# A change to a kernel

A Trainium2 kernel in Tile. Each change is traced through the code before it is run; then its result is given, and at the end why.

## The inputs

From the reference program:

~~~python
kernel_name = 'mk_sandwich_d1_jaxref_r4_2120cc'
_drawn_inputs = setup_inputs
def setup_inputs(seed: int=0):
    np.random.seed(seed)
    _w = jnp.asarray
    def _L0_attn_setup():
        import jax, jax.numpy as jnp
        import numpy as np
        DIM = 512
        HIDDEN = 1024
        BATCH = 4
        SEQ = 512
        key = jax.random.key(seed)
        ks = jax.random.split(key, 4)
        scale_in = 1.0 / np.sqrt(DIM)
        scale_out = 1.0 / np.sqrt(HIDDEN)
        return {'x': jax.random.normal(ks[0], (BATCH, SEQ, DIM), dtype=jnp.float32), 'W_in': jax.random.normal(ks[1], (HIDDEN, DIM), dtype=jnp.float32) * scale_in, 'b_in': jnp.zeros((HIDDEN,), dtype=jnp.float32), 'W_out': jax.random.normal(ks[2], (DIM, HIDDEN), dtype=jnp.float32) * scale_out, 'b_out': jnp.zeros((DIM,), dtype=jnp.float32), 'gamma': jnp.ones((HIDDEN,), dtype=jnp.float32), 'beta': jnp.zeros((HIDDEN,), dtype=jnp.float32)}
    _L0_attn_in = _L0_attn_setup()
    def _L0_ffn_setup():
        import jax, jax.numpy as jnp
        import numpy as np
        B, S, H, I = (1, 64, 512, 1536)
        def _quantized_matmul(x, w, scale):
            wq = w.astype(jnp.float8_e4m3fn).astype(x.dtype)
            y = jnp.einsum('bsi,io->bso', x, wq)
            return y * scale
        key = jax.random.key(seed)
        ks = jax.random.split(key, 7)
        return {'x': jax.random.normal(ks[0], (B, S, H), dtype=jnp.float32), 'gate_w': jax.random.normal(ks[1], (H, I), dtype=jnp.float32) * 0.02, 'up_w': jax.random.normal(ks[2], (H, I), dtype=jnp.float32) * 0.02, 'down_w': jax.random.normal(ks[3], (I, H), dtype=jnp.float32) * 0.02, 'gate_scale': jax.random.uniform(ks[4], (I,), dtype=jnp.float32, minval=0.5, maxval=1.5), 'up_scale': jax.random.uniform(ks[5], (I,), dtype=jnp.float32, minval=0.5, maxval=1.5), 'down_scale': jax.random.uniform(ks[6], (H,), dtype=jnp.float32, minval=0.5, maxval=1.5)}
    _L0_ffn_in = _L0_ffn_setup()
    _d = {'L0_attn_x': _L0_attn_in['x'], 'L0_attn_W_in': _L0_attn_in['W_in'], 'L0_attn_b_in': _L0_attn_in['b_in'], 'L0_attn_W_out': _L0_attn_in['W_out'], 'L0_attn_b_out': _L0_attn_in['b_out'], 'L0_attn_gamma': _L0_attn_in['gamma'], 'L0_attn_beta': _L0_attn_in['beta'], 'L0_ffn_gate_w': _L0_ffn_in['gate_w'], 'L0_ffn_up_w': _L0_ffn_in['up_w'], 'L0_ffn_down_w': _L0_ffn_in['down_w'], 'L0_ffn_gate_scale': _L0_ffn_in['gate_scale'], 'L0_ffn_up_scale': _L0_ffn_in['up_scale'], 'L0_ffn_down_scale': _L0_ffn_in['down_scale']}
    _x0 = _d['L0_attn_x']
    _d['L0_attn_x'] = jax.random.normal(jax.random.fold_in(jax.random.key(seed), 1), (2, 1024, 512), dtype=_x0.dtype)
    del _x0
    return _d
def setup_inputs(seed=0):
    import zlib
    import numpy as np
    out = dict(_drawn_inputs(seed))
    spreads = {'L0_attn_b_in': (0.0, 0.1),
     'L0_attn_b_out': (0.0, 0.1),
     'L0_attn_gamma': (1.0, 0.2),
     'L0_attn_beta': (0.0, 0.1)}
    factors = {}
    for name, (base, spread) in spreads.items():
        noise = np.random.default_rng([zlib.crc32(name.encode()), seed]).standard_normal(out[name].shape)
        drawn = base * np.exp(spread * noise) if base else spread * noise
        out[name] = jnp.asarray(drawn.astype(out[name].dtype))
    for name, factor in factors.items():
        out[name] = (out[name] * factor).astype(out[name].dtype)
    return out
~~~

## The kernel

This version passes the check below.

~~~python
from contextlib import ExitStack
from itertools import islice
import concourse.bass as bass
import concourse.tile as tile
from concourse import mybir
from concourse._compat import with_exitstack
from concourse.masks import make_identity
F32 = mybir.dt.float32
F32R = mybir.dt.float32r
F8 = mybir.dt.float8e4
I32 = mybir.dt.int32
AF = mybir.ActivationFunctionType
ALU = mybir.AluOpType
AX = mybir.AxisListType
PSUM = bass.MemoryType.PSUM
P = 128
EPS = 1e-5
EXP_MASK = 0x7F800000
HALF_BIT = 0x00400000
MAGIC_MIN = 1.5 * 2.0**14
F8_OVER = 1.58e33
G = 8
WARM = 80
@with_exitstack
def segmented(
    ctx: ExitStack,
    tc: tile.TileContext,
    x: bass.AP,
    w_in: bass.AP,
    w_out: bass.AP,
    per_hidden: bass.AP,
    per_ffn: bass.AP,
    b_out: bass.AP,
    down_scale: bass.AP,
    gate_w: bass.AP,
    up_w: bass.AP,
    down_w: bass.AP,
    out: bass.AP,
    flag: bass.AP,
    pool,
):
    nc = tc.nc
    B, S, D = x.shape
    H = w_in.shape[1]
    I = gate_w.shape[1]
    ND, NH, NI = D // P, H // P, I // P
    L = S // G
    GB = G * B
    WG = G - 1
    TT = P // GB
    K = 2 * TT
    N = K * GB
    NB = L // K
    def halved(k):
        return k < 2
    def tokens(t, i):
        k, j = divmod(i, 2)
        if halved(k):
            return t.rearrange("b (g s) d -> s (b g) d", g=G)[i * TT : (i + 1) * TT]
        return t[j].rearrange("(g s) d -> s g d", g=G)[k * K : (k + 1) * K]
    const = ctx.enter_context(tc.tile_pool(name="const", bufs=1))
    weights = ctx.enter_context(tc.tile_pool(name="weights", bufs=1))
    states = ctx.enter_context(tc.tile_pool(name="states", bufs=1))
    small = ctx.enter_context(tc.tile_pool(name="small", bufs=4))
    dram = ctx.enter_context(tc.tile_pool(name="dram", bufs=2, space=bass.MemoryType.DRAM))
    ps_t = ctx.enter_context(tc.tile_pool(name="ps_t", bufs=1, space=PSUM))
    ps_y = ctx.enter_context(tc.tile_pool(name="ps_y", bufs=2, space=PSUM))
    ps_d = ctx.enter_context(tc.tile_pool(name="ps_d", bufs=2, space=PSUM))
    ps_g = ctx.enter_context(tc.tile_pool(name="ps_g", bufs=3, space=PSUM))
    gate_sb = weights.tile([P, ND, I], F32R, name="gate_sb")
    up_sb = weights.tile([P, ND, I], F32R, name="up_sb")
    down_sb = weights.tile([P, NI, D], F32R, name="down_sb")
    wout_sb = weights.tile([P, NH, D], F32, name="wout_sb")
    const.tile([P, 8], F32, name="pad")
    hid = const.tile([P, 3, NH], F32, name="hid")
    ident = const.tile([P, P], F32, name="ident")
    mhalf = const.tile([P, 1], F32, name="mhalf")
    bias_u = const.tile([P, NH], F32, name="bias_u")
    coef = const.tile([P, NH, B, G], F32, name="coef")
    coefw = const.tile([P, NH, B, WG], F32, name="coefw")
    ones = const.tile([P, 1], F32, name="ones")
    idle = const.tile([P, N], mybir.dt.bfloat16, name="idle")
    ffs = const.tile([P, 2, NI], F32, name="ffs")
    bout_bc = const.tile([P, D], F32, name="bout_bc")
    dsc_bc = const.tile([P, D], F32, name="dsc_bc")
    W_PIECE = 768
    pieces = [
        t.rearrange("p c n -> p (c n)")[:, i : i + W_PIECE]
        for t in (gate_sb, up_sb, down_sb)
        for i in range(0, ND * I, W_PIECE)
    ]
    n_sums = len(pieces)
    sums = const.tile([P, n_sums], F32, name="sums")
    def constants():
        make_identity(nc, ident)
        nc.gpsimd.memset(mhalf, -0.5)
    def constants_hid():
        nc.vector.tensor_tensor(bias_u, hid[:, 0, :], hid[:, 1, :], ALU.add)
        for c in (coef, coefw):
            c = c.rearrange("p h b g -> p h (b g)")
            nc.vector.tensor_copy(c, hid[:, 2, :].unsqueeze(2).broadcast_to(c.shape))
    def stats(src):
        st = small.tile([P, nc.vector.BN_STATS_DIM], F32, tag="st", name="st")
        nc.vector.bn_stats(st, src)
        return mean_rstd(st)
    def mean_rstd(st):
        mv = small.tile([P, nc.vector.BN_AGGR_DIM], F32, tag="mv", name="mv", bufs=8)
        nc.vector.bn_aggr(mv, st)
        var = small.tile([P, 1], F32, tag="var", name="var")
        nc.gpsimd.tensor_scalar(var, mv[:, 1:2], EPS, 1.0, ALU.add, ALU.mult)
        rstd = small.tile([P, 1], F32, tag="rstd", name="rstd", bufs=8)
        nc.gpsimd.tensor_tensor(rstd, var, mhalf, ALU.pow)
        return mv[:, 0:1], rstd
    def transposed(pt, src):
        for dc in range(ND):
            nc.tensor.transpose(pt[:, dc, :], src[:, dc * P : (dc + 1) * P], ident)
    us = {}
    def at_step(k, t):
        return us[k][:, :, t] if halved(k) else us[k][:, :, :, t]
    def of_tile(i, hc):
        k, j = divmod(i, 2)
        if halved(k):
            return us[k][:, hc, j * TT : (j + 1) * TT].rearrange("p t b g -> p (t b g)")
        return us[k][:, hc, j].rearrange("p t g -> p (t g)")
    early = ExitStack()
    win_p = early.enter_context(tc.tile_pool(name="win_p", bufs=1))
    xp = early.enter_context(tc.tile_pool(name="xp", bufs=4))
    xw = early.enter_context(tc.tile_pool(name="xw", bufs=2))
    wst = early.enter_context(tc.tile_pool(name="wst", bufs=3))
    first = NB - WARM // K
    order = list(range(first, NB)) + list(range(first))
    held = {}
    win_sb = win_p.tile([P, ND, H], F32, name="win_sb")
    def load_x(n, j, queues=(nc.sync,)):
        i = 2 * order[n] + j
        x_t = held["x", n, j] = xp.tile([P, D], F32, tag="x", name=f"x_{i}")
        w = D // len(queues)
        for h, queue in enumerate(queues):
            at = slice(h * w, (h + 1) * w)
            queue.dma_start(out=x_t[:, at], in_=tokens(x, i)[:, :, at])
    def load_win(i):
        at = slice(i * H // 4, (i + 1) * H // 4)
        nc.sync.dma_start(out=win_sb[:, :, at], in_=w_in.rearrange("(c p) n -> p c n", p=P)[:, :, at])
    todo = []
    for dst, src in ((gate_sb, gate_w), (up_sb, up_w)):
        todo += [(dst, src, a, k, I // 3) for a in range(ND) for k in range(3)]
    todo += [(down_sb, down_w, a, 0, D) for a in range(NI)]
    n_quant = len(todo)
    def load_w(i):
        dst, src, a, k, w = todo[i]
        held["ws", i] = wst.tile([P, w], F32, tag="ws", name="ws")
        nc.sync.dma_start(out=held["ws", i], in_=src[a * P : (a + 1) * P, k * w : (k + 1) * w])
    def quant(i):
        q = held["q", i] = wst.tile([P, todo[i][4]], F8, tag="q", name="q")
        nc.scalar.activation(q, held["ws", i], AF.Copy, saturate=False)
    def expand(i, scalar=False):
        dst, _, a, k, w = todo[i]
        dst = dst[:, a, k * w : (k + 1) * w]
        if scalar:
            nc.scalar.copy(dst, held["q", i])
        else:
            nc.vector.tensor_copy(dst, held["q", i])
    HD = D // 2
    def stat(n, j, h):
        if h == 0:
            held["st", n, j] = small.tile([P, 2, nc.vector.BN_STATS_DIM], F32, tag="st2", name=f"st_{n}_{j}")
        st = held["st", n, j]
        nc.vector.bn_stats(st[:, h, :], held["x", n, j][:, h * HD : (h + 1) * HD])
        if h == 1:
            held["mr", n, j] = mean_rstd(st)
    def stat_x(n, j):
        held["mr", n, j] = stats(held["x", n, j])
    def norm(n, j, h):
        m, r = held["mr", n, j]
        xt = held["x", n, j][:, h * HD : (h + 1) * HD]
        nc.vector.tensor_scalar(xt, xt, m, r, ALU.subtract, ALU.mult)
    def trans_x(n, j):
        banks = ((ps_y, "py"), (ps_d, "pd"))
        if n == 0:
            pts = [pool.tile([P, ND // 2, P], F32, tag=tag, name=f"px_{n}_{j}_{tag}") for pool, tag in banks]
        else:
            pool, tag = banks[j]
            pt = pool.tile([P, ND, P], F32, tag=tag, name=f"px_{n}_{j}")
            pts = [pt[:, 0 : ND // 2], pt[:, ND // 2 : ND]]
        held["px", n, j] = pts
        for dc in range(ND):
            src = held["x", n, j][:, dc * P : (dc + 1) * P]
            nc.tensor.transpose(pts[2 * dc // ND][:, dc % (ND // 2), :], src, ident)
        if j == 0:
            held["xT", n] = [xw.tile([P, ND // 2, N], F32, tag=f"xT_{h}", name=f"xT_{n}_{h}") for h in range(2)]
    def copy_x(n, j, h, scalar=False):
        copy = nc.scalar.copy if scalar else nc.vector.tensor_copy
        copy(held["xT", n][h][:, :, j * P : (j + 1) * P], held["px", n, j][h])
    Q = 32
    PE_TURNS = 2
    def states_of(n):
        k = order[n]
        if k not in us:
            us[k] = states.tile([P, NH, K, B, G] if halved(k) else [P, NH, B, K, G], F32, name=f"us_{n}")
        return us[k]
    def norm_x(n, j):
        m, r = held["mr", n, j]
        xt = held["x", n, j]
        nc.vector.tensor_scalar(xt, xt, m, r, ALU.subtract, ALU.mult)
    def turn_x(n, j):
        room = states_of(n).rearrange("p a b c d -> p (a b c d)")[:, 0 : 2 * D]
        squares = held["sq", n] = room.rearrange("p (a c n) -> p a c n", a=P // Q, c=ND)
        nc.vector.transpose(
            squares[:, :, :, j * Q : (j + 1) * Q].rearrange("p a c n -> p c a n"),
            held["x", n, j].rearrange("p (c a n) -> p c a n", c=ND, a=P // Q),
        )
    def put_x(n):
        d = held["xd", n] = dram.tile([P // Q, Q, P // Q, 2 * P], F32, tag="xd", name=f"xd_{n}")
        for t in range(P // Q):
            nc.sync.dma_start(
                out=d[:, :, t].rearrange("a q x -> q a x"),
                in_=held["sq", n][t * Q : (t + 1) * Q].rearrange("q a c n -> q a (c n)"),
            )
    def get_x(n):
        held["xT", n] = []
        for h in range(2):
            xT = xw.tile([P, P // Q, ND // 2, 2 * Q], F32, tag=f"xT_{h}", name=f"xT_{n}_{h}")
            nc.sync.dma_start(
                out=xT.rearrange("p t c n -> p t (c n)"),
                in_=held["xd", n][:, :, :, h * P : (h + 1) * P].rearrange("a q t x -> (a q) t x"),
            )
            held["xT", n].append(xT)
    def mm_u(n, hc):
        states_of(n)
        pu = held["u", n, hc] = ps_g.tile([P, 2, N], F32, tag="pg", name=f"pu_{n}_{hc}")
        for dc in range(ND):
            if n < PE_TURNS:
                dst, rhs = pu[:, 0, :], held["xT", n][2 * dc // ND][:, dc % (ND // 2), :]
            else:
                dst, rhs = pu[:, 0, :].rearrange("p (t m) -> p t m", t=P // Q), held["xT", n][2 * dc // ND][:, :, dc % (ND // 2), :]
            nc.tensor.matmul(
                dst,
                lhsT=win_sb[:, dc, hc * P : (hc + 1) * P],
                rhs=rhs,
                start=(dc == 0),
                stop=(dc == ND - 1),
            )
    def evac_u(n, hc):
        dst, src = us[order[n]][:, hc].rearrange("p a b g -> p (a b g)"), held["u", n, hc][:, 0, :]
        if n >= PE_TURNS:
            dst = dst.rearrange("p (j t n) -> p t j n", j=2, n=Q)
            src = src.rearrange("p (t j n) -> p t j n", j=2, n=Q)
        nc.scalar.activation(dst, src, AF.Identity, bias=bias_u[:, hc : hc + 1])
    run = {"state": None}
    kept = []
    s0 = const.tile([P, NH, B, G], F32, name="s0")
    nc.gpsimd.memset(s0[:, :, :, 0], 0.0)
    def warm_step(k, t, last):
        z = small.tile([P, NH, B, WG], F32, tag="zw", name=f"zw_{k}_{t}", bufs=2)
        u = at_step(k, t)[:, :, :, 0:WG]
        if run["state"] is None:
            z = u
        else:
            nc.vector.tensor_tensor(z, coefw, run["state"], ALU.mult)
            nc.vector.tensor_tensor(z, z, u, ALU.add)
        s = small.tile([P, NH, B, WG], F32, tag="sw", name=f"sw_{k}_{t}", bufs=2)
        nc.scalar.activation(s, z, AF.Tanh)
        run["state"] = s
        if last:
            nc.vector.tensor_copy(s0[:, :, :, 1:G], s)
            run["state"] = s0
    def main_step(k, t):
        z = small.tile([P, NH, B, G], F32, tag="z", name=f"z_{k}_{t}", bufs=2)
        nc.vector.tensor_tensor(z, coef, run["state"], ALU.mult)
        u = run["state"] = at_step(k, t)
        nc.vector.tensor_tensor(z, z, u, ALU.add)
        nc.scalar.activation(u, z, AF.Tanh)
    def step(n, t):
        if n < WARM // K:
            warm_step(order[n], t, n == WARM // K - 1 and t == K - 1)
        else:
            main_step(order[n], t)
    both = (nc.sync, nc.scalar)
    load_x(0, 0, both)
    load_x(0, 1, both)
    nc.scalar.dma_start(out=hid, in_=per_hidden)
    nc.sync.dma_start(out=ffs, in_=per_ffn)
    load_win(0)
    load_win(1)
    load_x(1, 0)
    load_x(1, 1)
    load_win(2)
    load_win(3)
    load_x(2, 0)
    load_x(2, 1)
    for i in range(3):
        load_w(i)
    nc.vector.memset(idle, 0.0)
    nc.vector.memset(ones, 1.0)
    nc.scalar.activation(small.tile([P, 1], F32, tag="warm", name="warm", bufs=1), ones, AF.Silu)
    constants()
    for j in range(2):
        for h in range(2):
            stat(0, j, h)
    pi = ps_t.tile([P, ND, P], F32, tag="pt", name="pi")
    def busy(n):
        for _ in range(n):
            nc.tensor.matmul(pi[:, 0:2, :], lhsT=idle[:, 0:P], rhs=idle, start=True, stop=True)
    busy(26)
    for j in range(2):
        for h in range(2):
            norm(0, j, h)
        trans_x(0, j)
        busy(6 - 2 * j)
    for j in range(2):
        copy_x(0, j, 0, scalar=True)
        copy_x(0, j, 1)
    constants_hid()
    for j in range(2):
        for h in range(2):
            stat(1, j, h)
    for hc in range(NH):
        mm_u(0, hc)
        if hc in (4, 5):
            trans_x(1, hc - 4)
        if hc == 0:
            for j in range(2):
                for h in range(2):
                    norm(1, j, h)
        if hc in (5, 6):
            for h in range(2):
                copy_x(1, hc - 5, h)
        if hc == 6:
            for j in range(2):
                stat_x(2, j)
        evac_u(0, hc)
        if hc in (4, 5, 6):
            quant(hc - 4)
            expand(hc - 4)
            load_w(hc - 1)
    load_x(3, 0)
    load_x(3, 1)
    nc.sync.dma_start(out=bout_bc, in_=b_out.partition_broadcast(P))
    nc.sync.dma_start(out=dsc_bc, in_=down_scale.partition_broadcast(P))
    R = 14
    events = []
    def at(place, f, *a, **k):
        events.append((place, len(events), lambda: f(*a, **k)))
    n_steps = (WARM // K + 2) * K
    ahead = (NB - 1) * R
    for i in range(ahead):
        at(i * 16 / R, step, *divmod(i, K))
    qi = 3
    for n in range(NB - 1):
        mine = []
        for t in range(16):
            p = 16 * n + t
            if t % 2 == 0:
                at(p, mm_u, n + 1, t // 2)
            if t % 2 == 1:
                at(p, evac_u, n + 1, t // 2)
            if t in (0, 2, 4, 8, 12) and qi < n_quant and (t < 12 or n < 5):
                at(p, quant, qi)
                mine.append(qi)
                if qi + 3 < n_quant:
                    at(p, load_w, qi + 3)
                qi += 1
            if t in (4, 5, 6, 11) and mine:
                at(p, expand, mine.pop(0))
            if t == 14 and mine:
                at(p, expand, mine.pop(0), scalar=True)
            if n + 2 < NB:
                if t < 4:
                    at(p, turn_x if t % 2 else norm_x, n + 2, t // 2)
                if t == 3:
                    at(p, put_x, n + 2)
                if t == 7:
                    at(p, get_x, n + 2)
            if n + 3 < NB and t in (12, 14):
                at(p, stat_x, n + 3, (t - 12) // 2)
            if n + 4 < NB and t in (10, 11):
                at(p, load_x, n + 4, t - 10)
            if n in (1, 2, 3, 4) and t == 9:
                c = slice((n - 1) * NH // 4, n * NH // 4)
                at(p, nc.sync.dma_start, out=wout_sb[:, c], in_=w_out.rearrange("(c p) d -> p c d", p=P)[:, c])
        assert not mine
    for _, _, f in sorted(events, key=lambda e: e[:2]):
        f()
    assert qi == n_quant
    early.close()
    late = ctx.enter_context(ExitStack())
    late.enter_context(tc.tile_pool(name="shift", bufs=1)).tile([P, 48], F32, name="shift")
    hw = late.enter_context(tc.tile_pool(name="hw", bufs=2))
    yw = late.enter_context(tc.tile_pool(name="yw", bufs=2))
    fw = late.enter_context(tc.tile_pool(name="fw", bufs=2))
    own_x = ExitStack()
    xr = own_x.enter_context(tc.tile_pool(name="xr", bufs=4))
    def load_r(i):
        k, j = divmod(i, 2)
        if k < 2:
            held["x", i] = xr.tile([P, D], F32, tag="xr", name=f"xr_{i}")
        else:
            held["x", i] = us[k - 1].rearrange("p a b c d -> p (a b c d)")[:, j * D : (j + 1) * D]
        nc.sync.dma_start(out=held["x", i], in_=tokens(x, i))
    def mm_y(i, part=range(NH)):
        if part[0] == 0:
            held["py", i] = ps_y.tile([P, D], F32, tag="py", name=f"py_{i}")
        for hc in part:
            nc.tensor.matmul(
                held["py", i],
                lhsT=of_tile(i, hc),
                rhs=wout_sb[:, hc, :],
                start=(hc == 0),
                stop=(hc == NH - 1),
            )
    def y_in(i):
        y = held["y", i] = yw.tile([P, D], F32, tag="y", name=f"y_{i}", bufs=1)
        nc.vector.tensor_tensor(y, held["py", i], bout_bc, ALU.add)
        held["ymr", i] = stats(y)
    def y_resid(i):
        m, r = held["ymr", i]
        x1 = held["x", i]
        nc.vector.scalar_tensor_tensor(x1, held["y", i], r, x1, ALU.mult, ALU.add)
        c = held["c", i] = small.tile([P, 1], F32, tag="c", name=f"c_{i}", bufs=8)
        nc.gpsimd.tensor_tensor(c, m, r, ALU.mult)
        held["xmr", i] = stats(x1)
    def y_norm(i):
        m, r = held["xmr", i]
        h = held["h", i] = yw.tile([P, D], F32, tag="h", name=f"h_{i}")
        nc.vector.tensor_scalar(h, held["x", i], m, r, ALU.subtract, ALU.mult)
    def trans_h(i):
        pool, tag = (ps_d, "pd") if i == 1 else (ps_t, "pt")
        pt = held["ph", i] = pool.tile([P, ND, P], F32, tag=tag, name=f"ph_{i}")
        transposed(pt, held["h", i])
    def turn_h(i):
        j = i % 2
        room = us[0].rearrange("p a b c d -> p (a b c d)").rearrange("p (m a c n) -> p m a c n", m=2, a=P // Q, c=ND)
        squares, held["hr"] = room[:, 0], room[:, 1]
        nc.vector.transpose(
            squares[:, :, :, j * Q : (j + 1) * Q].rearrange("p a c n -> p c a n"),
            held["h", i].rearrange("p (c a n) -> p c a n", c=ND, a=P // Q),
        )
        if j == 1:
            for a in range(P // Q):
                for t in range(P // Q):
                    nc.sync.dma_start(
                        out=held["hr"][a * Q : (a + 1) * Q, t], in_=squares[t * Q : (t + 1) * Q, a]
                    )
    def split_h(i):
        k, j = i // 2, i % 2
        if j == 0:
            held["hT", k] = hw.tile([P, ND, N], F32R, tag="hT", name=f"hT_{k}")
            held["hL", k] = hw.tile([P, ND, N], F32R, tag="hL", name=f"hL_{k}")
        hT, hL = (held[a, k][:, :, j * P : (j + 1) * P] for a in ("hT", "hL"))
        if k == 0:
            src = held["ph", i]
        else:
            hT, hL = (t.rearrange("p c (t n) -> p t c n", n=Q) for t in (hT, hL))
            src = held["hr"][:, :, :, j * Q : (j + 1) * Q]
        nc.scalar.copy(hT, src)
        nc.vector.tensor_tensor(hL, src, hT.bitcast(F32), ALU.subtract)
    def mm_g(i):
        k, fc = divmod(i, NI)
        pg = held["g", i] = ps_g.tile([P, 2, N], F32, tag="pg", name=f"pg_{i}")
        for n, w in enumerate((gate_sb, up_sb)):
            for dc in range(ND):
                for part in ("hT", "hL"):
                    nc.tensor.matmul(
                        pg[:, n, :],
                        lhsT=w[:, dc, fc * P : (fc + 1) * P],
                        rhs=held[part, k][:, dc, :],
                        start=(dc == 0 and part == "hT"),
                        stop=(dc == ND - 1 and part == "hL"),
                    )
    last = NB * NI - 1
    LATE = 8
    def kept_f(i, part):
        n = i - (last - 1 - LATE)
        if not 0 <= n < LATE:
            return None
        if n == 0 and part == 0:
            own_x.close()
            kf = late.enter_context(tc.tile_pool(name="kf", bufs=1))
            held["kf"] = [
                hw.tile([P, ND, N], F32R, tag="hT", name="kf_0"),
                hw.tile([P, ND, N], F32R, tag="hL", name="kf_1"),
                kf.tile([P, ND, N], F32R, tag="kf_2", name="kf_2"),
                kf.tile([P, ND, N], F32R, tag="kf_3", name="kf_3"),
            ]
        return held["kf"][2 * (n // ND) + part][:, n % ND, :]
    def gate(i, at=slice(0, N)):
        if at.start == 0:
            held["gate", i] = fw.tile([P, N], F32, tag="gate", name=f"gate_{i}")
        g = held["gate", i][:, at]
        nc.scalar.activation(g, held["g", i][:, 0, at], AF.Silu, scale=ffs[:, 0, i % NI : i % NI + 1])
    def f_in(i, at=slice(0, N)):
        if at.start == 0:
            held["f", i] = fw.tile([P, N], F32, tag="f", name=f"f_{i}")
            held["fH", i] = kept_f(i, 0) or fw.tile([P, N], F32R, tag="fH", name=f"fH_{i}")
        f, g = held["f", i][:, at], held["gate", i][:, at]
        nc.vector.scalar_tensor_tensor(
            f, held["g", i][:, 1, at], ffs[:, 1, i % NI : i % NI + 1], g, ALU.mult, ALU.mult
        )
        nc.scalar.copy(held["fH", i][:, at], f)
    def f_low(i, at=slice(0, N)):
        if at.start == 0:
            held["fL", i] = kept_f(i, 1) or fw.tile([P, N], F32R, tag="fL", name=f"fL_{i}")
        nc.vector.tensor_tensor(
            held["fL", i][:, at], held["f", i][:, at], held["fH", i][:, at].bitcast(F32), ALU.subtract
        )
    def down(i, j, halves=None):
        k, fc = divmod(i, NI)
        if 2 * k + j == 2 * NB - 1:
            if fc == 0:
                held["d", k, 0] = ps_d.tile([P, D], F32, tag="pd", name=f"pd_{k}_{j}")
                held["d", k, 1] = ps_y.tile([P, D], F32, tag="py", name=f"pe_{k}_{j}")
            at = [slice(h * HD, (h + 1) * HD) for h in (halves or range(2))]
            dst = [held["d", k, h][:, 0:HD] for h in (halves or range(2))]
        else:
            if fc == 0:
                held["d", 2 * k + j] = ps_d.tile([P, D], F32, tag="pd", name=f"pd_{k}_{j}")
            at, dst = [slice(0, D)], [held["d", 2 * k + j]]
        for part in ("fH", "fL"):
            for o, c in zip(dst, at):
                nc.tensor.matmul(
                    o,
                    lhsT=held[part, i][:, j * P : (j + 1) * P],
                    rhs=down_sb[:, fc, c],
                    start=(fc == 0 and part == "fH"),
                    stop=(fc == NI - 1 and part == "fL"),
                )
    def o_in(i):
        o = held["o", i] = pool.tile([P, D], F32, tag="o", name=f"o_{i}", bufs=2)
        nc.vector.tensor_tensor(o, held["d", i], dsc_bc, ALU.mult)
    def o_stat(i):
        held["omr", i] = stats(held["o", i])
    def o_out(i):
        m, r = held["omr", i]
        o = held["o", i]
        c = small.tile([P, 1], F32, tag="cc", name=f"cc_{i}")
        nc.vector.scalar_tensor_tensor(c, m, r, held["c", i], ALU.mult, ALU.add)
        nc.vector.scalar_tensor_tensor(o, o, r, held["x", i], ALU.mult, ALU.add)
        nc.vector.tensor_scalar(o, o, c, None, ALU.subtract)
        nc.sync.dma_start(out=tokens(out, i), in_=o)
    def check_piece(n):
        junk = fw.tile([P, W_PIECE], F8, tag="junk", name=f"junk_{n}", bufs=1)
        nc.scalar.activation(
            junk, pieces[n].bitcast(F32), AF.Copy, accum_out=sums[:, n : n + 1], saturate=False
        )
    def verdict():
        bad = small.tile([P, NH, B, WG], F32, tag="bad", name="bad", bufs=1)
        nc.vector.tensor_tensor(bad, at_step(NB - 1, K - 1)[:, :, :, 0:WG], s0[:, :, :, 1:G], ALU.not_equal)
        bad2 = small.tile([P, 2], F32, tag="bad2", name="bad2", bufs=1)
        nc.vector.tensor_reduce(bad2[:, 0:1], bad.rearrange("p h b g -> p (h b g)"), AX.X, ALU.max)
        off = small.tile([P, n_sums], F32, tag="off", name="off", bufs=1)
        nc.vector.tensor_scalar(off, sums, 0.0, 0.0, ALU.mult, ALU.not_equal)
        nc.vector.tensor_reduce(bad2[:, 1:2], off, AX.X, ALU.max)
        pf = ps_t.tile([P, ND, P], F32, tag="pt", name="pf")
        nc.tensor.matmul(pf[0:1, 0, 0:2], lhsT=ones, rhs=bad2, start=True, stop=True)
        n = small.tile([1, 1], F32, tag="n", name="n", bufs=1)
        nc.vector.tensor_reduce(n, pf[0:1, 0, 0:2], AX.X, ALU.add)
        nc.vector.tensor_copy(flag, n)
    for i in range(4):
        load_r(i)
    for i in range(2):
        mm_y(i)
    for i in range(ahead, n_steps):
        step(*divmod(i, K))
        if i == n_steps - TT:
            mm_y(2)
            y_in(0)
        if i == n_steps - 6:
            y_resid(0)
        if i == n_steps - 3:
            y_in(1)
        if i == n_steps - 2:
            y_norm(0)
    trans_h(0)
    y_resid(1)
    y_in(2)
    y_norm(1)
    split_h(0)
    mm_y(3, range(3))
    trans_h(1)
    mm_y(3, range(3, NH))
    split_h(1)
    y_resid(2)
    STEPS = (4, 3, 0, 0, 0, 2, 2, 2, 2, 1, 0, 0)
    STEPS_0 = (4, 1, 0, 1, 1, 2, 1, 2, 2, 1, 0, 1)
    for i in range(last + 1):
        k, fc = divmod(i, NI)
        more = k + 1 < NB
        steps = iter(())
        if k + 2 < NB:
            plan = STEPS if k else STEPS_0
            t0 = sum(plan[:fc])
            steps = iter(range(t0, t0 + plan[fc]))
        A, B_ = 2 * k + 2, 2 * k + 3
        def go(n):
            for t in islice(steps, n):
                main_step(k + 2, t)
        if i <= last:
            mm_g(i)
        if i >= 2:
            for j in range(2 if i - 2 < last - 1 - LATE else 1):
                down(i - 2, j)
        if more and k and fc < 2:
            mm_y(A + fc)
        live = i >= 1
        if live:
            gate(i - 1)
            f_in(i - 1)
        if more and fc == 2:
            y_norm(A)
        elif more and fc == 3:
            turn_h(A)
        elif more and fc == 4:
            y_norm(B_)
        elif more and fc == 10:
            pass
        else:
            go(1)
        if live:
            f_low(i - 1)
        if more and fc == 1 and k:
            y_in(A)
            go(1)
        ends = [2 * k - 2, 2 * k - 1] if k else []
        if fc == 1 and k:
            for j in ends:
                o_in(j)
            go(1)
        if k and fc == (1 if more else 2):
            for j in ends:
                o_stat(j)
            go(1)
        if more and fc == 1 and k:
            y_resid(A)
        for j in ends:
            if fc == (1 if more else 3 + j % 2):
                o_out(j)
                go(1)
        if more and fc == 2:
            y_in(B_)
        if more and fc == 3:
            y_resid(B_)
        if more and fc == 4:
            go(1 if k == 0 else 0)
            turn_h(B_)
        if more and fc == 10:
            split_h(A)
            split_h(B_)
        if not more and fc in (6, 7):
            x1 = held["x", 2 * k + fc - 6]
            nc.vector.tensor_scalar(x1, x1, held["c", 2 * k + fc - 6], None, ALU.subtract)
        go(K)
        if k + 2 < NB and fc == 8:
            for j in range(2):
                load_r(2 * k + 4 + j)
        if k + 2 < NB and fc in (3, 6, 9, 11):
            check_piece(4 * k + (3, 6, 9, 11).index(fc))
        if k + 2 == NB and fc == 7:
            verdict()
            others = [e for e in mybir.ALL_ENGINES if e != mybir.EngineType.PE]
            redo = nc.values_load(flag[0:1, 0:1], engines=others, min_val=0, max_val=2 * P)
    A, B_ = 2 * NB - 2, 2 * NB - 1
    halves = [slice(j * P, (j + 1) * P) for j in range(2)]
    down(last - 1, 0)
    for n in range(2):
        down(last - 1 - LATE + n, 1)
    for at in halves:
        gate(last, at)
    for at in halves:
        f_in(last, at)
    for at in halves:
        f_low(last, at)
    down(last, 0)
    for h in range(2):
        for i in range(last - 1 - LATE + 2, last + 1):
            down(i, 1, (h,))
    o_in(A)
    o_stat(A)
    m, r = held["omr", A]
    oA = held["o", A]
    nc.scalar.activation(oA, oA, AF.Identity, bias=m, scale=-1.0)
    oB = held["o", B_] = pool.tile([P, D], F32, tag="o", name="o_last", bufs=2)
    st = small.tile([P, 2, nc.vector.BN_STATS_DIM], F32, tag="st2", name="st_last")
    cols = [slice(h * HD, (h + 1) * HD) for h in range(2)]
    for h, at in enumerate(cols):
        nc.vector.tensor_tensor(oB[:, at], held["d", NB - 1, h][:, 0:HD], dsc_bc[:, at], ALU.mult)
        nc.vector.bn_stats(st[:, h, :], oB[:, at])
        if h == 0:
            nc.vector.scalar_tensor_tensor(oA, oA, r, held["x", A], ALU.mult, ALU.subtract, reverse1=True)
            kept.append((nc.sync, tokens(out, A), oA))
    m, r = mean_rstd(st)
    nc.vector.tensor_scalar(oB, oB, m, None, ALU.subtract)
    for at, queue in zip(cols, (nc.sync, nc.scalar)):
        nc.vector.scalar_tensor_tensor(oB[:, at], oB[:, at], r, held["x", B_][:, at], ALU.mult, ALU.add)
        kept.append((queue, tokens(out, B_)[:, :, at], oB[:, at]))
    late = nc.values_load(flag[0:1, 0:1], engines=[mybir.EngineType.PE], min_val=0, max_val=2 * P)
    redo = bass.RuntimeValue.of_register_unchecked(bass.RegisterHandles(redo.val.handles + late.val.handles))
    return redo, kept
def rnn_then_quantized_glu(tc: tile.TileContext, *args):
    nc = tc.nc
    with tc.tile_pool(name="verdict", bufs=1) as pool:
        flag = pool.tile([1, 1], I32, name="flag")
        with tc.manual_schedule():
            redo, kept = segmented(tc, *args, flag, pool)
        with tc.If(redo > 0, preferred_fallthrough_block=True) as branch:
            sequential(tc, *args)
        with branch.Else():
            for queue, dst, o in kept:
                queue.dma_start(out=dst, in_=o)
@with_exitstack
def sequential(
    ctx: ExitStack,
    tc: tile.TileContext,
    x: bass.AP,
    w_in: bass.AP,
    w_out: bass.AP,
    per_hidden: bass.AP,
    per_ffn: bass.AP,
    b_out: bass.AP,
    down_scale: bass.AP,
    gate_w: bass.AP,
    up_w: bass.AP,
    down_w: bass.AP,
    out: bass.AP,
):
    nc = tc.nc
    B, S, D = x.shape
    H = w_in.shape[1]
    I = gate_w.shape[1]
    ND, NH, NI = D // P, H // P, I // P
    T = P
    NCHUNK = S // T
    J = NH * B
    N = B * T
    const = ctx.enter_context(tc.tile_pool(name="g_const", bufs=1))
    weights = ctx.enter_context(tc.tile_pool(name="g_weights", bufs=1))
    xpool = ctx.enter_context(tc.tile_pool(name="g_xpool", bufs=3))
    seqp = ctx.enter_context(tc.tile_pool(name="g_seqp", bufs=2))
    work = ctx.enter_context(tc.tile_pool(name="g_work", bufs=2))
    small = ctx.enter_context(tc.tile_pool(name="g_small", bufs=4))
    fpool = ctx.enter_context(tc.tile_pool(name="g_fpool", bufs=NI + 4))
    ps_t = ctx.enter_context(tc.tile_pool(name="g_ps_t", bufs=1, space=PSUM))
    ps_u = ctx.enter_context(tc.tile_pool(name="g_ps_u", bufs=2, space=PSUM))
    ps_y = ctx.enter_context(tc.tile_pool(name="g_ps_y", bufs=2, space=PSUM))
    ps_g = ctx.enter_context(tc.tile_pool(name="g_ps_g", bufs=3, space=PSUM))
    x_tiles = {}
    def load_x(c):
        xt = xpool.tile([P, B, D], F32, tag="x", name=f"x_{c}")
        nc.sync.dma_start(out=xt, in_=x[:, c * T : (c + 1) * T, :].rearrange("b p d -> p b d"))
        x_tiles[c] = xt
    load_x(0)
    hid = const.tile([P, 3, NH], F32, name="hid")
    nc.sync.dma_start(out=hid, in_=per_hidden)
    win_sb = weights.tile([P, ND, H], F32, name="win_sb")
    for dc in range(ND):
        nc.sync.dma_start(out=win_sb[:, dc, :], in_=w_in[dc * P : (dc + 1) * P, :])
    load_x(1)
    gate_sb = weights.tile([P, ND, I], F32, name="gate_sb")
    up_sb = weights.tile([P, ND, I], F32, name="up_sb")
    down_sb = weights.tile([P, NI, D], F32, name="down_sb")
    wout_sb = weights.tile([P, NH, D], F32, name="wout_sb")
    for dst, src in ((gate_sb, gate_w), (up_sb, up_w)):
        for dc in range(ND):
            nc.sync.dma_start(out=dst[:, dc, :], in_=src[dc * P : (dc + 1) * P, :])
    for g in range(NI // 4):
        nc.sync.dma_start(
            out=down_sb[:, 4 * g : 4 * g + 4, :],
            in_=down_w[4 * g * P : (4 * g + 4) * P, :].rearrange("(c p) d -> p c d", p=P),
        )
    nc.sync.dma_start(out=wout_sb, in_=w_out.rearrange("(c p) d -> p c d", p=P))
    ffs = const.tile([P, 2, NI], F32, name="ffs")
    nc.sync.dma_start(out=ffs, in_=per_ffn)
    bout_bc = const.tile([P, D], F32, name="bout_bc")
    nc.sync.dma_start(out=bout_bc, in_=b_out.partition_broadcast(P))
    dsc_bc = const.tile([P, D], F32, name="dsc_bc")
    nc.sync.dma_start(out=dsc_bc, in_=down_scale.partition_broadcast(P))
    ident = const.tile([P, P], F32, name="ident")
    make_identity(nc, ident)
    mhalf = const.tile([P, 1], F32, name="mhalf")
    nc.vector.memset(mhalf, -0.5)
    bias_u = const.tile([P, NH], F32, name="bias_u")
    nc.vector.tensor_tensor(bias_u, hid[:, 0, :], hid[:, 1, :], ALU.add)
    coef = const.tile([P, NH, B, 2], F32, name="coef")
    nc.vector.memset(coef, 0.0)
    for b in range(B):
        nc.vector.tensor_copy(coef[:, :, b, 1], hid[:, 2, :])
    coef2 = coef.rearrange("p h b k -> p (h b k)")
    def stats(src):
        st = small.tile([P, nc.vector.BN_STATS_DIM], F32, tag="st", name="st")
        nc.vector.bn_stats(st, src)
        mv = small.tile([P, nc.vector.BN_AGGR_DIM], F32, tag="mv", name="mv", bufs=6)
        nc.vector.bn_aggr(mv, st)
        var = small.tile([P, 1], F32, tag="var", name="var")
        nc.gpsimd.tensor_scalar(var, mv[:, 1:2], EPS, None, ALU.add)
        rstd = small.tile([P, 1], F32, tag="rstd", name="rstd", bufs=6)
        nc.gpsimd.tensor_tensor(rstd, var, mhalf, ALU.pow)
        return mv, rstd
    def normed(dst, src, mv_rstd):
        mv, rstd = mv_rstd
        nc.vector.tensor_scalar(dst, src, mv[:, 0:1], rstd, ALU.subtract, ALU.mult)
    def transposed(dst, src, b):
        pt = ps_t.tile([P, ND, P], F32, tag="pt", name="pt")
        for dc in range(ND):
            nc.tensor.transpose(pt[:, dc, :], src[:, dc * P : (dc + 1) * P], ident)
        nc.scalar.copy(dst[:, :, b * P : (b + 1) * P], pt)
    def quantize_units(w):
        flat = w.rearrange("p c n -> p (c n)")
        units = []
        for s in range(0, flat.shape[1], 512):
            ws = flat[:, s : s + 512]
            def unit(ws=ws):
                m = work.tile([P, 512], F32, tag="qm", name="qm")
                t = work.tile([P, 512], F32, tag="qt", name="qt")
                nc.scalar.activation(t, ws, AF.Copy, scale=2.0**20)
                nc.vector.tensor_scalar(
                    m.bitcast(I32), t.bitcast(I32), EXP_MASK, HALF_BIT, ALU.bitwise_and, ALU.bitwise_or
                )
                nc.vector.scalar_tensor_tensor(t, m, MAGIC_MIN, ws, ALU.max, ALU.add)
                nc.vector.scalar_tensor_tensor(m, m, MAGIC_MIN, t, ALU.max, ALU.subtract)
                nc.vector.scalar_tensor_tensor(t, m, F8_OVER, m, ALU.mult, ALU.mult)
                nc.vector.scalar_tensor_tensor(ws, t, 0.0, m, ALU.mult, ALU.subtract)
            units.append(unit)
        return units
    pairs = {}
    def pre_units(c):
        xt = x_tiles[c]
        held = {}
        def first():
            held["xT"] = work.tile([P, ND, N], F32, tag="xT", name=f"xT_{c}")
            pairs[c] = seqp.tile([P, T + 1, J, 2], F32, tag="pairs", name=f"pairs_{c}")
        def stat(b):
            held["s", b] = stats(xt[:, b, :])
        def norm(b):
            held["n", b] = work.tile([P, D], F32, tag="xn", name=f"xn_{c}_{b}")
            normed(held["n", b], xt[:, b, :], held["s", b])
        def trans(b):
            transposed(held["xT"], held["n", b], b)
        def mm(hc):
            pu = held["u", hc] = ps_u.tile([P, N], F32, tag="pu", name=f"pu_{c}_{hc}")
            for dc in range(ND):
                nc.tensor.matmul(
                    pu,
                    lhsT=win_sb[:, dc, hc * P : (hc + 1) * P],
                    rhs=held["xT"][:, dc, :],
                    start=(dc == 0),
                    stop=(dc == ND - 1),
                )
        def evac(hc):
            nc.scalar.activation(
                pairs[c][:, 0:T, hc * B : (hc + 1) * B, 1].rearrange("p t b -> p b t"),
                held["u", hc].rearrange("p (b t) -> p b t", b=B),
                AF.Identity,
                bias=bias_u[:, hc : hc + 1],
            )
        def step(hc):
            if hc < NH:
                mm(hc)
            if hc >= 1:
                evac(hc - 1)
        units = [first]
        units += [lambda b=b: stat(b) for b in range(B)]
        units += [lambda b=b: norm(b) for b in range(B)]
        units += [lambda b=b: trans(b) for b in range(B)]
        units += [lambda hc=hc: step(hc) for hc in range(NH + 1)]
        return units
    def y_units(c):
        xt = x_tiles[c]
        held = {}
        def mm(b):
            py = held["p", b] = ps_y.tile([P, D], F32, tag="py", name=f"py_{c}_{b}")
            for hc in range(NH):
                nc.tensor.matmul(
                    py,
                    lhsT=pairs[c][:, 1 : T + 1, hc * B + b, 0],
                    rhs=wout_sb[:, hc, :],
                    start=(hc == 0),
                    stop=(hc == NH - 1),
                )
        def evac(b):
            y = held["y", b] = work.tile([P, D], F32, tag="y", name=f"y_{c}_{b}")
            nc.vector.tensor_tensor(y, held["p", b], bout_bc, ALU.add)
            held["s", b] = stats(y)
        def resid(b):
            y = held["y", b]
            normed(y, y, held["s", b])
            nc.vector.tensor_tensor(xt[:, b, :], xt[:, b, :], y, ALU.add)
        return (
            [lambda b=b: mm(b) for b in range(B)]
            + [lambda b=b: evac(b) for b in range(B)]
            + [lambda b=b: resid(b) for b in range(B)]
        )
    def ffn_units(c):
        x1 = x_tiles[c]
        held = {}
        def first():
            held["hT"] = work.tile([P, ND, N], F32, tag="xT", name=f"hT_{c}")
        def stat(b):
            held["s", b] = stats(x1[:, b, :])
        def norm(b):
            held["n", b] = work.tile([P, D], F32, tag="xn", name=f"h_{c}_{b}")
            normed(held["n", b], x1[:, b, :], held["s", b])
        def trans(b):
            transposed(held["hT"], held["n", b], b)
        def mm(fc):
            pg = held["g", fc] = ps_g.tile([P, 2, N], F32, tag="pg", name=f"pg_{c}_{fc}")
            for k, w in enumerate((gate_sb, up_sb)):
                for dc in range(ND):
                    nc.tensor.matmul(
                        pg[:, k, :],
                        lhsT=w[:, dc, fc * P : (fc + 1) * P],
                        rhs=held["hT"][:, dc, :],
                        start=(dc == 0),
                        stop=(dc == ND - 1),
                    )
        def evac(fc):
            pg = held["g", fc]
            g = work.tile([P, N], F32, tag="gate", name=f"gate_{c}_{fc}")
            nc.scalar.activation(g, pg[:, 0, :], AF.Silu, scale=ffs[:, 0, fc : fc + 1])
            f = held["f", fc] = fpool.tile([P, N], F32, tag="f", name=f"f_{c}_{fc}")
            nc.vector.scalar_tensor_tensor(f, pg[:, 1, :], ffs[:, 1, fc : fc + 1], g, ALU.mult, ALU.mult)
        def step(fc):
            if fc < NI:
                mm(fc)
            if fc >= 1:
                evac(fc - 1)
        def down(b):
            pd = held["d", b] = ps_y.tile([P, D], F32, tag="py", name=f"pd_{c}_{b}")
            for fc in range(NI):
                nc.tensor.matmul(
                    pd,
                    lhsT=held["f", fc][:, b * P : (b + 1) * P],
                    rhs=down_sb[:, fc, :],
                    start=(fc == 0),
                    stop=(fc == NI - 1),
                )
        def devac(b):
            o = held["o", b] = work.tile([P, D], F32, tag="o", name=f"o_{c}_{b}")
            nc.vector.tensor_tensor(o, held["d", b], dsc_bc, ALU.mult)
            held["t", b] = stats(o)
        def fin(b):
            o = held["o", b]
            normed(o, o, held["t", b])
            nc.vector.tensor_tensor(o, o, x1[:, b, :], ALU.add)
            nc.sync.dma_start(out=out[b, c * T : (c + 1) * T, :], in_=o)
        units = [first]
        for f, n in ((stat, B), (norm, B), (trans, B), (step, NI + 1), (down, B), (devac, B), (fin, B)):
            units += [lambda f=f, i=i: f(i) for i in range(n)]
        return units
    for unit in pre_units(0):
        unit()
    nc.vector.memset(pairs[0][:, 0, :, 0], 0.0)
    for c in range(NCHUNK):
        units = []
        if c == 0:
            units += quantize_units(gate_sb) + quantize_units(up_sb)
        if c >= 1:
            units += y_units(c - 1)
        if c + 1 < NCHUNK:
            units += pre_units(c + 1)
        if c == 0:
            units += quantize_units(down_sb)
        if c >= 1:
            units += ffn_units(c - 1)
        if 1 <= c and c + 2 < NCHUNK:
            units.append(lambda c=c: load_x(c + 2))
        if c == 0 and NCHUNK > 2:
            load_x(2)
        done = 0
        for t in range(T):
            z = small.tile([P, J, 2], F32, tag="z", name=f"z_{c}_{t}")
            nc.vector.tensor_tensor_scan(
                z.rearrange("p j k -> p (j k)"),
                coef2,
                pairs[c][:, t, :, :].rearrange("p j k -> p (j k)"),
                0.0,
                ALU.mult,
                ALU.add,
            )
            if t == T - 1 and c + 1 < NCHUNK:
                for unit in units[done:]:
                    unit()
                done = len(units)
                nc.scalar.activation(pairs[c + 1][:, 0, :, 0], z[:, :, 1], AF.Tanh)
            nc.scalar.activation(pairs[c][:, t + 1, :, 0], z[:, :, 1], AF.Tanh)
            upto = (t + 1) * len(units) // T
            for unit in units[done:upto]:
                unit()
            done = max(done, upto)
    for unit in y_units(NCHUNK - 1) + ffn_units(NCHUNK - 1):
        unit()
def kernel(**inputs):
    import numpy as np
    import concourse.bacc as bacc
    from concourse.bass_utils import run_bass_kernel_spmd
    a = {k[3:]: np.asarray(v) for k, v in inputs.items()}
    def columns(*names):
        return np.ascontiguousarray(np.stack([a[n].reshape(-1, P).T for n in names], axis=1))
    laid = {
        "x": np.ascontiguousarray(a["attn_x"]),
        "w_in": np.ascontiguousarray(a["attn_W_in"].T),
        "w_out": np.ascontiguousarray(a["attn_W_out"].T),
        "per_hidden": columns("attn_b_in", "attn_beta", "attn_gamma"),
        "per_ffn": columns("ffn_gate_scale", "ffn_up_scale"),
        "b_out": np.ascontiguousarray(a["attn_b_out"]),
        "down_scale": np.ascontiguousarray(a["ffn_down_scale"]),
        "gate_w": np.ascontiguousarray(a["ffn_gate_w"]),
        "up_w": np.ascontiguousarray(a["ffn_up_w"]),
        "down_w": np.ascontiguousarray(a["ffn_down_w"]),
    }
    nc = bacc.Bacc("TRN2", target_bir_lowering=False, num_devices=1)
    args = [
        nc.dram_tensor(f"in_{n}_dram", v.shape, mybir.dt.from_np(v.dtype), kind="ExternalInput").ap()
        for n, v in laid.items()
    ]
    args.append(nc.dram_tensor("out_dram", laid["x"].shape, F32, kind="ExternalOutput").ap())
    with tile.TileContext(nc) as tc:
        rnn_then_quantized_glu(tc, *args)
    r = run_bass_kernel_spmd(nc, [{f"in_{n}_dram": v for n, v in laid.items()}], core_ids=[0])
    return r.results[0]["out_dram"]
~~~

## The check

Each version is built for the chip and then run in the instruction-level simulator with its race detector on. The run must end, and the outputs must be finite and agree with the reference within bounds. A version can fail by a data race, a semaphore race, a deadlock, NaN or inf, wrong values, a read of memory that it has not written, or a refusal by the build. The simulator fills memory that was never written with NaN and refuses most reads of bytes that still belong to an earlier tile. Tile gives a tile its slot at its first write; tiles of one tag take their slots in the order in which the code first writes them, while other ready work may be reordered; a deadlock over slots is found when the kernel is built.

## Change 1, to the kernel above

~~~diff
--- before.py
+++ after.py
@@ -20,7 +20,7 @@
 MAGIC_MIN = 1.5 * 2.0**14
 F8_OVER = 1.58e33
 G = 8
-WARM = 80
+WARM = 72
 @with_exitstack
 def segmented(
     ctx: ExitStack,
@@ -127,7 +127,9 @@
     xp = early.enter_context(tc.tile_pool(name="xp", bufs=4))
     xw = early.enter_context(tc.tile_pool(name="xw", bufs=2))
     wst = early.enter_context(tc.tile_pool(name="wst", bufs=3))
-    first = NB - WARM // K
+    W_BLOCKS = -(-WARM // K)
+    SKIP = W_BLOCKS * K - WARM
+    first = NB - W_BLOCKS
     order = list(range(first, NB)) + list(range(first))
     held = {}
     win_sb = win_p.tile([P, ND, H], F32, name="win_sb")
@@ -271,8 +273,8 @@
         nc.vector.tensor_tensor(z, z, u, ALU.add)
         nc.scalar.activation(u, z, AF.Tanh)
     def step(n, t):
-        if n < WARM // K:
-            warm_step(order[n], t, n == WARM // K - 1 and t == K - 1)
+        if n < W_BLOCKS:
+            warm_step(order[n], t, n == W_BLOCKS - 1 and t == K - 1)
         else:
             main_step(order[n], t)
     both = (nc.sync, nc.scalar)
@@ -337,14 +339,14 @@
     load_x(3, 1)
     nc.sync.dma_start(out=bout_bc, in_=b_out.partition_broadcast(P))
     nc.sync.dma_start(out=dsc_bc, in_=down_scale.partition_broadcast(P))
-    R = 14
+    R = 13
     events = []
     def at(place, f, *a, **k):
         events.append((place, len(events), lambda: f(*a, **k)))
-    n_steps = (WARM // K + 2) * K
+    n_steps = WARM + 2 * K
     ahead = (NB - 1) * R
     for i in range(ahead):
-        at(i * 16 / R, step, *divmod(i, K))
+        at(i * 16 / R, step, *divmod(i + SKIP, K))
     qi = 3
     for n in range(NB - 1):
         mine = []
@@ -560,7 +562,7 @@
     for i in range(2):
         mm_y(i)
     for i in range(ahead, n_steps):
-        step(*divmod(i, K))
+        step(*divmod(i + SKIP, K))
         if i == n_steps - TT:
             mm_y(2)
             y_in(0)
~~~

### Trace

1. The diff, hunk by hunk.
 - `WARM` goes from 80 to 72.
 - `W_BLOCKS = -(-WARM // K)` and `SKIP = W_BLOCKS * K - WARM` are new, and `first` uses `W_BLOCKS`. These set `order`, hence which block each `us_n` tile holds.
 - `step` tests `n < W_BLOCKS`. This picks warm or main steps and the moment `s0[..., 1:G]` is filled.
 - `R` goes from 14 to 13, `n_steps` becomes `WARM + 2 * K`, and the event loop calls `step` on `divmod(i + SKIP, K)`. This touches the order of steps against `mm_u`/`evac_u` and the `us` tiles.
 - The late loop adds the same `SKIP`.
 No pool, tag, shape or PSUM tile changes.

2. Constants. B=2, S=1024, D=512 and H=1024 give ND=4, NH=8, NI=12, L=128, GB=16, TT=8, K=16, N=256 and NB=8. Before: 80//16 = 5 warm blocks, `first` = 3, `order` = [3,4,5,6,7,0,1,2]. After: W_BLOCKS = 5, SKIP = 8, `first` = 3, so `order` is the same. All x loads, turns and projections are therefore as before. There is no space change.

3. Does the first warm step read something valid? i=0 gives divmod(8,16) = (0,8). `run["state"] is None`, so `z = u` from `at_step(order[0], 8)`. The main preamble ran `mm_u(0, hc)` and `evac_u(0, hc)` for all eight hc before any event, so `us_0` is whole. Skipping t=0..7 only shortens the warm-up. This closes.

4. Does the hand-over to main steps still happen once? `last` is true at n=4, t=15, which is i=71. There `s0[:, :, :, 1:G]` is written and the state becomes `s0`, whose group 0 was set by the gpsimd memset. The next step, i=72, is (5,0), `main_step(order[5]=0, 0)`. Correct.

5. Late loop: `ahead` = 7*13 = 91 and `n_steps` = 104, so i=91..103 gives flat indices 99..111, that is (6,3) to (6,15). Block `order[6]` = 1 is finished at (6,15).
 - `mm_y(0)` and `mm_y(1)` before the loop read block 0, finished at flat 95, i=87, inside `ahead`.
 - `mm_y(2)` runs after i = 104-8 = 96, flat 104 = (6,8). It reads t=0..7 of block 1, all done by flat 103.
 - The triggers 98, 101 and 102 all lie in 91..103.
 This half is consistent.

6. Is every block's pre-activation evacuated before its steps read it, given the shift in the events? The event list places step i at `i * 16 / R`. For block n+1, `at(p, mm_u, n + 1, t // 2)` falls on even t, and `at(p, evac_u, n + 1, t // 2)` on odd t, with p = 16n+t. So `evac_u(m, hc)` for block m sits at place 16(m-1) + 2*hc + 1, the last (hc=7) at 16m-1. The first step of block m was i=16m in the old code and is i=16m-8 now.
 - Old: m=1 gives i=16 at 16*16/14 = 18.29, after 15. m=2 gives 36.57, after 31. Safe.
 - New: m=1 gives i=8 at 8*16/13 = 9.85. The last evacuation of block 1 is at 15.

7. Trace the events around 9.85. Evacuations of block 1 already emitted: hc=0 at 1, hc=1 at 3, hc=2 at 5, hc=3 at 7, hc=4 at 9. Still to come: hc=5 at 11, hc=6 at 13, hc=7 at 15. The step is `warm_step(order[1]=4, 0, False)`. `us[4]` exists, since `mm_u(1, 0)` called `states_of(1)` at place 0, so Python raises no KeyError. The access is `u = at_step(k, t)[:, :, :, 0:WG]`, where `at_step` is `us[k][:, :, :, t]`, covering all eight hc. `nc.vector.tensor_tensor(z, z, u, ALU.add)` thus reads hc 5, 6 and 7.

8. Could anything else have written those bytes of `us_1`? `turn_x` writes scratch into state tiles only for turn n+2 onward, so block 1 never gets it; turns 0 and 1 go through `trans_x` and PSUM. `us_1` has its own name in the `states` pool with bufs=1, so no earlier tile shares its slot. The hc 5..7 part is untouched at that point, and the simulator holds NaN there.

9. Could the scheduler move the later `evac_u` in front of the read? Dependencies follow program order: the read comes first in the emitted list (`sorted(events, key=lambda e: e[:2])` then `f()`), so the later activation becomes a write after that read and is held behind it. The order is fixed as a bad one, not left open; that rules out a race as the form of the fault.

10. Further steps of block 1: i=9 at 11.08 reads after hc=5 (place 11) but before hc=6 and 7; i=10 at 12.31 and i=11 at 13.54 and i=12 at 14.77 still precede hc=7 at 15. i=13 at 16.0 is the first after it.

11. Block 2: i=24 at 29.54, while hc=7 is evacuated at 31. `turn_x` scratch fills only the first 2*D = 1024 of 2048 elements per partition, that is hc 0..3, so hc=7 is unwritten here too. i=25 at 30.77 likewise. Block 3: i=40 at 49.23 against 47, so from there on it is safe. The last, block 6: i=88 at 108.31 against 95, safe.

12. Would the verdict and the `sequential` fallback absorb this? The fallback only repairs a finite mismatch after the fact; the unwritten read happens earlier in the run and is itself a failure of the check.

13. Weighing. The remainder of the edit (state hand-over, late loop, `mm_y` timing) holds up. The certain fault is at i=8: the VectorE add reads `us_1` rows hc 5..7 before `evac_u(1, 5..7)` writes them, on every schedule. The expected report is a read of memory never written; NaN carried into `z` would be the consequence of the same access.

Verdict before the run: it reads memory that it has not written, or goes out of bounds (chance of passing: 3 in 100).

### Result

The version read memory that it had not written, or went out of bounds.

~~~text
RuntimeError: Attempt to read data for sbuf tensor us_1_361 (id: 73) accessed memory that's partially uninitialized
~~~

## Trying a fix

Steps 6, 7 and 10 found this fault: `us_1_361` is block 1's state tile, read partially uninitialized from i=8, place 9.85, while its last evacuation stands at 15. The unshifted place expression must move with `SKIP`, which also cures step 11's block 2.

~~~diff
--- before.py
+++ after.py
@@ -347,5 +347,5 @@
     ahead = (NB - 1) * R
     for i in range(ahead):
-        at(i * 16 / R, step, *divmod(i + SKIP, K))
+        at(SKIP + i * (16 * (NB - 1) - SKIP) / ahead, step, *divmod(i + SKIP, K))
     qi = 3
     for n in range(NB - 1):
~~~

Places become 8 + 8i/7. Blocks 1 to 6 start at 17.14, 35.43, 53.71, 72, 90.29 and 108.57, after evacuations at 15, 31, 47, 63, 79 and 95. The last place is 110.86. Counts, slots and the late loop stay. The hidden risk is convergence in 72 steps: an inexact hand-over sets `flag` and takes `sequential`, which should still give right values. A pass is very likely. Chance of passing: 91 in 100.

The patched version passed the check.

The run confirms the check passes, not which branch ran, nor anything on a chip, where it was not run. The patch cures the fault. "must move with `SKIP`" is too strong: a constant of 5.2 added to the old places also clears blocks 1 and 2. It gives up the first eight places' overlap with steps, and the spacing of 16/13 becomes 8/7; `WARM`, `SKIP` and `ahead` stay. The code shows no other place to mend.

## Why change 1 failed

The event order decides it, by the way Tile tracks dependencies: a read emitted before the write that should feed it becomes a write after read, so nothing delays the read. Before the change i=16 fell at 18.29, after 15.

A chip would truly read stale bytes. All seven such reads lie in warm-up blocks, 46 warm steps follow the last, and `verdict` can choose `sequential`. Whether the output would be wrong is unclear; not run.

The trace in hindsight. Steps 6 and 7 decided it. The recount agrees with steps 10 and 11. Step 12 is false in "only repairs a finite mismatch": `verdict` also tests `sums` with `ALU.mult` by 0.0 and `ALU.not_equal` 0.0, which flags inf or NaN from the weight pieces. Its conclusion, that the unwritten read fails first, stands. The result settles step 13's choice between the refused read and NaN. Step 11's second place, block 2, is mended in the patched version too: i=24 falls at 35.43, after 31.

To carry over. When a change offsets which step an event index denotes, or alters the spacing of the events, recompute the first step of each block against the place of its last producing event; a producer listed later in program order becomes a write after the read, not a wait.
